# A change to a kernel

A Trainium2 kernel in raw Bass. Each change is traced through the code before it is run; then its result is given, and at the end why.

## The inputs

From the reference program:

~~~python
kernel_name = 'mk_decoder_postln_d1_seqx_r4_a0d5a2'
~~~

The reference program's inputs, by name, type and shape:

~~~text
x: float32 [4, 512, 512]
ctx_2048: float32 [4, 1024, 512]
mask_BxS2_bf1: bool [4, 1024]
L0_attn_q_proj: float32 [512, 512]
L0_attn_q_bias: float32 [512]
L0_attn_k_proj: float32 [512, 512]
L0_attn_k_bias: float32 [512]
L0_attn_v_proj: float32 [512, 512]
L0_attn_v_bias: float32 [512]
L0_attn_out_proj: float32 [512, 512]
L0_attn_out_bias: float32 [512]
L0_xattn_Wq: float32 [512, 512]
L0_xattn_Wk: float32 [512, 128]
L0_xattn_Wv: float32 [512, 128]
L0_xattn_Wo: float32 [512, 512]
L0_ffn_w_gate: float32 [2048, 512]
L0_ffn_w_up: float32 [2048, 512]
L0_ffn_w_down: float32 [512, 2048]
~~~

## The kernel

This version passes the check below. Parts that the changes do not touch are left out, as marked.

~~~python
import numpy as np
import concourse.bass as bass
from concourse import mybir
from contextlib import ExitStack
F32 = mybir.dt.float32
BF16 = mybir.dt.bfloat16
U8 = mybir.dt.uint8
ACT = mybir.ActivationFunctionType
ALU = mybir.AluOpType
AX = mybir.AxisListType
P = 128
B, S, D = 4, 512, 512
S2 = 1024
H, DH = 16, 32
G = 4
HPG = H // G
I = 2048
KT = D // P
NT = S // P
KVT = S2 // P
MI = I // P
EPS = 1e-5
SCALE = DH ** -0.5
MAGIC = 1.5 * 2.0 ** 23
# ... lines 25 to 27 left out
        def sb(name, shape, dt=F32):
            return ctx.enter_context(nc.sbuf_tensor("a_" + name, shape, dt))
        def sem(name):
            return ctx.enter_context(nc.semaphore("a_" + name))
# ... lines 32 to 35 left out
        ident = sb("ident", [P, P])
        eps = sb("eps", [P, 1])
# ... lines 38 to 50 left out
        stats = sb("stats", [P, B, 6])
        mean = sb("mean", [P, B])
        dif = sb("dif", [P, B])
        sq = sb("sq", [P, B])
        var = sb("var", [P, B])
        std = sb("std", [P, B])
        rstd = sb("rstd", [P, B])
# ... lines 58 to 61 left out
        consts_in = sem("consts_in")
# ... lines 63 to 74 left out
        var_ready = sem("var_ready")
        std_done = sem("std_done")
# ... lines 77 to 138 left out
            def project(i, b, first=False):
                for w in range(3):
                    n = 3 * b + w
                    if not first or n >= NRING:
                        pe.wait_ge(qkv_taken, 3 * B * i + n - NRING + 1)
                    for k in range(KT):
                        last = nc.tensor.matmul(slot(i, n), xT[:, k, b, :], w_qkv[:, k, w * D:(w + 1) * D],
                                                start=k == 0, stop=k == KT - 1)
                    last.then_inc(qkv_done, 1)
            def slot(i, n):
                return ps_qkv[n % 4][:]
            def transpose(i):
                for b in range(B):
                    pe.wait_ge(ctx_ready, B * i + b + 1)
                    if b or not (isinstance(i, int) and i == 0):
                        pe.wait_ge(t_taken, B * i + b)
                    for k in range(KT):
                        last = nc.tensor.transpose(ps_t[:, k * P:(k + 1) * P], cx[:, b, k * P:(k + 1) * P], ident[:])
                    last.then_inc(t_done, 1)
# ... lines 158 to 192 left out
            def link(ins):
                done[0] += 1
                ins.then_inc(step, 1)
                dve.wait_ge(step, start[0] + done[0])
# ... lines 197 to 286 left out
        for kind, n, at in (("T", 0, 2), ("T", 1, 4), ("T", 2, 6), ("T", 3, 7), ("Q", 0, 9), ("Q", 1, 11), ("Q", 2, 13),
                            ("Q", 3, 15), ("K", 0, 17), ("K", 1, 19), ("V", 0, 21), ("V", 1, 24)):
# ... lines 289 to 303 left out
def cross_attention(nc, A, x_sb):
    with ExitStack() as ctx:
        def sb(name, shape, dt=F32):
            return ctx.enter_context(nc.sbuf_tensor("c_" + name, shape, dt))
        def sem(name):
            return ctx.enter_context(nc.semaphore("c_" + name))
# ... lines 310 to 313 left out
        ident = sb("ident", [P, P])
        ident_b = sb("ident_b", [P, P], BF16)
        ones = sb("ones", [P, DH])
        eps = sb("eps", [P, 1])
# ... lines 318 to 346 left out
        stats = sb("stats", [P, NT, 6])
        mean = sb("mean", [P, NT])
        dif = sb("dif", [P, NT])
        sq = sb("sq", [P, NT])
        var = sb("var", [P, NT])
        std = sb("std", [P, NT])
        rstd = sb("rstd", [P, NT])
# ... lines 354 to 356 left out
        ps_job = ctx.enter_context(nc.psum_tensor("c_ps_job", [P, S], F32))
        consts_in = sem("consts_in")
# ... lines 359 to 361 left out
        small_set = sem("small_set")
# ... lines 363 to 373 left out
        job_done = sem("job_done")
        job_taken = sem("job_taken")
# ... lines 376 to 381 left out
        var_ready = sem("var_ready")
        std_done = sem("std_done")
# ... lines 384 to 400 left out
        def _(sp):
# ... lines 402 to 405 left out
            def load(b):
                sp.dma_start(ctxT[:], A["ctxT"][bass.ds(b, 1)].rearrange("o (k p) s -> p (o k) s", p=P)).then_inc(ctx_in, 16)
                src = x_sb[:].rearrange("p (t b) d -> p t b d", b=B)[:, :, bass.ds(b, 1), :].rearrange("p t o d -> p t (o d)")
                sp.dma_start(xcur[:], src).then_inc(ctx_in, 16)
            def stack(b, half):
                for q_dst, k_dst, q_parts, k_parts, done in ((q1, k1, (q_hi, q_hi, q_mid), (k_hi, k_mid, k_hi), stack1_in),
                                                             (q2, k2, (q_mid, q_hi, q_lo), (k_mid, k_lo, k_hi), stack2_in)):
                    for r in range(3):
                        rows = slice(32 * r, 32 * r + 32)
                        for j in range(HPG):
                            dst = q_dst[rows, half].rearrange("p (g j) s -> p g j s", j=HPG)[:, :, j, :]
                            sp.dma_start(dst, q_parts[r][32 * j:32 * j + 32, 2 * half:2 * half + 2, :]).then_inc(done[half], 16)
                        for g in range(2):
                            at = 32 * (2 * half + g)
# ... lines 420 to 437 left out
            def batch(b, last):
                later = not isinstance(b, int)
# ... lines 440 to 467 left out
        def _(pool):
            nc.gpsimd.memset(q2[96:128], 0.0).then_inc(q2_zeroed, 1)
            pool.wait_ge(q2_zeroed, 1)
            def batch(b, last):
                for n in range(BLOCKS):
                    u, kt, p = block_of(n)
                    if kt == 0:
                        continue
                    pool.wait_ge(exp_done, BLOCKS * b + n + 1)
                    to = acc[:, 2 * p:2 * p + 2, :]
                    p_new = probs[:, n % RING, :].rearrange("p (h s) -> p h s", h=2)
                    if kt == 1:
                        if p == 0 and (u or not isinstance(b, int) or b):
                            if u:
                                pool.wait_ge(job_done, job(b, last, ("den", u - 1, 0)) + 1)
                            else:
                                pool.wait_ge(job_done, NJ * b + PRE - NT)
                        old = probs[:, (n - 2) % RING, :].rearrange("p (h s) -> p h s", h=2)
                    else:
                        pool.wait_ge(summed, ADDS * b + add_of(n) - 2)
                        old = to
                    nc.gpsimd.tensor_tensor(to, old, p_new, ALU.add).then_inc(summed, 1)
# ... lines 490 to 494 left out
        def _(act):
# ... lines 496 to 516 left out
            def take_parts(b, kind, n, at):
# ... lines 518 to 521 left out
                scale = SCALE if kind == "Q" else 1.0
# ... lines 523 to 554 left out
            def batch(b, last):
                for n in range(BLOCKS):
                    act.wait_ge(s_done, BLOCKS * b + n + 1)
                    if n >= RING or not isinstance(b, int) or b:
                        old = n - RING
                        act.wait_ge(pv_done, G * KVT * b + old // 2 + 1)
                        act.wait_ge(summed, (ADDS * b + add_of(old)) if old >= 0 else ADDS * b + 0)
                    nc.scalar.activation(probs[:, n % RING, :], ps_s[n % 2][:], ACT.Exp).then_inc(exp_done, 1)
                    if n % BPU == 1 and n > BPU:
                        take_group(b, n // BPU - 1)
                    side(b, last, n)
                take_group(b, G - 1)
                if not last:
                    act.wait_ge(job_taken, job(b, last, ("V", 1, 0)) + 1)
                    take_v(b + 1)
                side(b, last, BLOCKS)
                act.wait_ge(var_ready, b + 1)
                nc.scalar.activation(std[:], var[:], ACT.Sqrt, bias=eps[:, 0:1], scale=1.0 / D).then_inc(std_done, 1)
# ... lines 573 to 578 left out
        def _(pe):
# ... lines 580 to 643 left out
            def batch(b, last):
                for n in range(BLOCKS):
                    u, kt, p = block_of(n)
                    half = u // 2
# ... lines 648 to 678 left out
        def _(dve):
            done, start = [0], [0]
            def link(ins):
                done[0] += 1
                ins.then_inc(step, 1)
                dve.wait_ge(step, start[0] + done[0])
# ... lines 685 to 715 left out
            def group(b, last, u):
                at = job(b, last, ("den", u, 0))
                dve.wait_ge(job_done, at + 1)
                nc.vector.reciprocal(rden[:], ps_job[:]).then_inc(job_taken, 1)
                dve.wait_ge(job_taken, at + 1)
                dve.wait_ge(pv_taken, G * b + u + 1)
                nc.vector.tensor_tensor(cT[:, u, :], cT[:, u, :], rden[:], ALU.mult).then_inc(group_ready, 1)
                dve.wait_ge(group_ready, G * b + u + 1)
            def norm(b, last):
                def x_of(t):
                    return x_sb[:, bass.ds(t * B + b, 1), :].rearrange("p o d -> p (o d)")
                for t in range(NT):
                    at = job(b, last, ("out", t, 0))
                    dve.wait_ge(job_done, at + 1)
                    nc.vector.tensor_tensor(y[:, t, :], ps_job[:], x_of(t), ALU.add).then_inc(job_taken, 1)
                    dve.wait_ge(job_taken, at + 1)
# ... lines 732 to 736 left out
                nc.vector.scalar_tensor_tensor(out=var[:], in0=sq[:], scalar=D / 4.0, in1=var[:], op0=ALU.mult,
                                               op1=ALU.add).then_inc(var_ready, 1)
                link(nc.vector.tensor_scalar(mean[:], mean[:], 0.5, None, ALU.mult))
                dve.wait_ge(std_done, b + 1)
                link(nc.vector.reciprocal(rstd[:], std[:]))
                for t in range(NT):
                    nc.vector.tensor_scalar(x_of(t), y[:, t, :], mean[:, t:t + 1], rstd[:, t:t + 1], ALU.subtract,
                                            ALU.mult).then_inc(x_ready, 1)
# ... lines 745 to 760 left out
            def batch(b, last):
                for n in range(BLOCKS + 1):
                    side(b, last, n)
                norm(b, last)
            dve.wait_ge(consts_in, 16 * 8)
            nc.vector.memset(eps[:], EPS).then_inc(small_set, 1)
            nc.vector.memset(ones[:], 1.0).then_inc(small_set, 1)
            nc.vector.tensor_scalar(mask_b[:], mask[:], -MASKED, MASKED, ALU.mult, ALU.add).then_inc(mask_ready, 1)
# ... lines 769 to 777 left out
            per = done[0]
            first = start[0] + per
# ... lines 780 to 786 left out
def quantize_weights(nc, A, w_sb, w_mean):
    with ExitStack() as ctx:
        def sb(name, shape, dt=F32):
            return ctx.enter_context(nc.sbuf_tensor("w_" + name, shape, dt))
        def sem(name):
            return ctx.enter_context(nc.semaphore("w_" + name))
        N = D * I // P
        raw = sb("raw", [P, 2, N])
        ones = sb("ones", [P, P])
        total = sb("total", [P, 3])
        rmean = sb("rmean", [P, 3])
        ps = ctx.enter_context(nc.psum_tensor("w_ps", [P, 512], F32))
# ... lines 799 to 806 left out
        block = ctx.enter_context(nc.Block())
        @block.sync
        def _(sp):
            for m, name in enumerate(("w_gate", "w_up", "w_down")):
                if m == 2:
                    sp.wait_ge(written, 1)
                sp.dma_start(raw[:, m % 2, :].rearrange("p (k n) -> p k n", n=A[name].shape[1]),
                             A[name].rearrange("(k p) n -> p k n", p=P)).then_inc(raw_in[m], 16)
# ... lines 815 to 820 left out
        def _(pe):
            pe.wait_ge(ones_set, 1)
            for m in range(3):
# ... lines 824 to 826 left out
                nc.tensor.matmul(ps[:, 0:1], ones[:], total[:, m:m + 1], start=True, stop=True).then_inc(totalled, 1)
        @block.vector
        def _(dve):
            nc.vector.memset(ones[:], 1.0).then_inc(ones_set, 1)
            for m in range(3):
                w = raw[:, m % 2, :]
                dve.wait_ge(totalled, m + 1)
                nc.vector.tensor_scalar(w_mean[:, m:m + 1], ps[:, 0:1], 1.0 / (D * I), EPS, ALU.mult,
                                        ALU.max).then_inc(mean_ready, 1)
                dve.wait_ge(mean_ready, m + 1)
                nc.vector.reciprocal(rmean[:, m:m + 1], w_mean[:, m:m + 1]).then_inc(clipped, 1)
                dve.wait_ge(clipped, 2 * m + 1)
                nc.vector.tensor_scalar(w, w, rmean[:, m:m + 1], 1.0, ALU.mult, ALU.min).then_inc(clipped, 1)
                dve.wait_ge(clipped, 2 * m + 2)
                nc.vector.tensor_scalar(w, w, -1.0, MAGIC, ALU.max, ALU.add).then_inc(biased, 1)
                dve.wait_ge(biased, m + 1)
                nc.vector.tensor_scalar(w_sb[m][:], w, MAGIC, None, ALU.subtract).then_inc(written, 1)
def feed_forward(nc, A, x_sb, w_sb, w_mean, out):
    with ExitStack() as ctx:
        def sb(name, shape, dt=F32):
# ... lines 847 to 1046 stand in the diff
            def link(ins):
# ... lines 1048 to 1163 stand in the diff
        self_attention(nc, A, x_sb)
        cross_attention(nc, A, x_sb)
        w_sb = [ctx.enter_context(nc.sbuf_tensor(f"w_{n}", [P, D * I // P], BF16)) for n in ("gate", "up", "down")]
        w_mean = ctx.enter_context(nc.sbuf_tensor("w_mean", [P, 3], F32))
        quantize_weights(nc, A, w_sb, w_mean)
        feed_forward(nc, A, x_sb, w_sb, w_mean, out)
def kernel(**inputs):
    import numpy as _np
    import concourse.bacc as _bacc
    from concourse import mybir as _mybir
    from concourse.bass_utils import run_bass_kernel_spmd as _run
    g = {k: _np.asarray(v) for k, v in inputs.items()}
    x = g["x"]
    arrays = {
        "xT_t": x.transpose(2, 0, 1).reshape(D, B, NT, P).transpose(2, 0, 1, 3),
        "x_t": x.reshape(B, NT, P, D).transpose(1, 2, 0, 3),
        "w_qkv": _np.concatenate([g[f"L0_attn_{n}_proj"].T for n in "qkv"], axis=1),
        "b_qkv": _np.concatenate([g[f"L0_attn_{n}_bias"] for n in "qkv"]),
        "w_out": g["L0_attn_out_proj"].T,
        "b_out": g["L0_attn_out_bias"],
        "ident": _np.eye(P, dtype=_np.float32),
# ... lines 1185 to 1191 left out
    q_ext = _np.zeros((32, H, S), bf16)
    k1_ext = _np.zeros((32, 2, S2), bf16)
    k2_ext = _np.zeros((32, 2, S2), bf16)
    of_query = parts(-slopes[:, None] * _np.arange(S, dtype=_np.float32))
# ... lines 1196 to 1204 left out
    had = _np.ones((1, 1), _np.float32)
    while len(had) < P:
        had = _np.block([[had, had], [had, -had]])
    arrays.update({
        "w_gate": g["L0_ffn_w_gate"].T, "w_up": g["L0_ffn_w_up"].T, "w_down": g["L0_ffn_w_down"].T, "had": had,
# ... lines 1210 to 1212 left out
        "ident_b": _np.eye(P, dtype=bf16), "q_ext": q_ext, "k1_ext": k1_ext, "k2_ext": k2_ext,
    })
    nc = _bacc.Bacc("TRN2", target_bir_lowering=False, num_devices=1)
    maps, A = {}, {}
    for name, a in arrays.items():
        a = _np.ascontiguousarray(a)
        maps["in_" + name] = a
        A[name] = nc.dram_tensor("in_" + name, a.shape, _mybir.dt.from_np(a.dtype), kind="ExternalInput").ap()
# ... lines 1221 to 1224 left out
~~~

## The check

Each version is built for the chip and then run in the instruction-level simulator with its race detector on. The run must end, and the outputs must be finite and agree with the reference within bounds. A version can fail by a data race, a semaphore race, a deadlock, NaN or inf, wrong values, a read of memory that it has not written, or a refusal by the build. The simulator fills memory that was never written with NaN and refuses most reads of bytes that still belong to an earlier tile.

## Change 1, to the kernel above

~~~diff
--- before.py
+++ after.py
@@ -847,200 +847,298 @@
             return ctx.enter_context(nc.sbuf_tensor("f_" + name, shape, dt))
         def sem(name):
             return ctx.enter_context(nc.semaphore("f_" + name))
+        TILES = NT * B
+        CH = I // D
         w_gate, w_up = (w_sb[m][:].rearrange("p (k n) -> p k n", k=KT) for m in range(2))
         w_down = w_sb[2][:].rearrange("p (m n) -> p m n", m=MI)
         ident = sb("ident", [P, P])
         ident_b = sb("ident_b", [P, P], BF16)
         had = sb("had", [P, P])
-        ones = sb("ones", [P, P])
         magic = sb("magic", [P, 1])
         eps = sb("eps", [P, 1])
+        minus_half = sb("minus_half", [P, 1])
+        half = sb("half", [P, 1])
+        one_dth = sb("one_dth", [P, 1])
         up_scale = sb("up_scale", [P, 1])
         down_scale = sb("down_scale", [P, 1])
-        amax = sb("amax", [P, NT])
-        inv = sb("inv", [P, NT])
-        rec = sb("rec", [P, NT])
-        rx = sb("rx", [P, NT])
-        xr = sb("xr", [P, D])
-        xq = sb("xq", [P, NT, D], BF16)
-        xqT = sb("xqT", [P, KT, S], BF16)
-        spread = sb("spread", [P, NT, P])
-        step_row = sb("step_row", [P, S])
-        gate = sb("gate", [P, 2, S])
-        act_g = sb("act_g", [P, 2, S])
-        hT = sb("hT", [P, MI, S])
-        ya = sb("ya", [P, 2, I])
-        yb = sb("yb", [P, 2, I])
-        ymax = sb("ymax", [P, NT])
-        yA = sb("yA", [P, NT])
-        yr = sb("yr", [P, NT])
-        ys = sb("ys", [P, NT])
-        yf = sb("yf", [P, NT])
-        yq = sb("yq", [P, 2, I], BF16)
-        yqT = sb("yqT", [P, 2, I], BF16)
-        z = sb("z", [P, NT, D])
-        res = sb("res", [P, NT, D])
-        stats = sb("stats", [P, NT, 6])
-        mean = sb("mean", [P, NT])
-        dif = sb("dif", [P, NT])
-        sq = sb("sq", [P, NT])
-        var = sb("var", [P, NT])
-        std = sb("std", [P, NT])
-        rstd = sb("rstd", [P, NT])
-        ps_big = ctx.enter_context(nc.psum_tensor("f_ps_big", [P, 4, S], F32))
-        ps_small = ctx.enter_context(nc.psum_tensor("f_ps_small", [P, S], F32))
-        ps_tr = ctx.enter_context(nc.psum_tensor("f_ps_tr", [P, I], BF16))
-        ps_down = ctx.enter_context(nc.psum_tensor("f_ps_down", [P, D], F32))
+        amax = sb("amax", [P, 2])
+        x_step = sb("x_step", [P, 2])
+        x_rec = sb("x_rec", [P, 2])
+        gate_scale = sb("gate_scale", [P, 2])
+        h_scale = sb("h_scale", [P, 2])
+        x_rounded = sb("x_rounded", [P, D])
+        xq = sb("xq", [P, 2, D], BF16)
+        xqT = sb("xqT", [P, 2, D], BF16)
+        act_g = sb("act_g", [P, 2, D])
+        h = sb("h", [P, 2, I])
+        mix_a = sb("mix_a", [P, I])
+        mix_b = sb("mix_b", [P, I])
+        mixed = sb("mixed", [P, 2, I])
+        hT = sb("hT", [P, I])
+        y_max = sb("y_max", [P, 2])
+        y_abs = sb("y_abs", [P, 2])
+        y_rec = sb("y_rec", [P, 2])
+        y_scale = sb("y_scale", [P, 2])
+        y_step = sb("y_step", [P, 2])
+        y_rounded = sb("y_rounded", [P, I])
+        yq = sb("yq", [P, I], BF16)
+        yqT = sb("yqT", [P, I], BF16)
+        z = sb("z", [P, 2, D])
+        res = sb("res", [P, 2, D])
+        stats = sb("stats", [P, 2, 6])
+        mean = sb("mean", [P, 2])
+        dif = sb("dif", [P, 2])
+        sq = sb("sq", [P, 2])
+        var = sb("var", [P, 2])
+        rstd = sb("rstd", [P, 2])
+        ps_g = ctx.enter_context(nc.psum_tensor("f_ps_g", [P, D], F32))
+        ps_u = ctx.enter_context(nc.psum_tensor("f_ps_u", [P, D], F32))
+        ps_y = ctx.enter_context(nc.psum_tensor("f_ps_y", [P, I], F32))
+        ps_job = [ctx.enter_context(nc.psum_tensor(f"f_ps_job{n}", [P, D], F32)) for n in range(2)]
         consts_in = sem("consts_in")
         small_set = sem("small_set")
         xq_ready = sem("xq_ready")
-        small_done = sem("small_done")
-        small_taken = sem("small_taken")
-        gu_done = sem("gu_done")
-        gate_scaled = sem("gate_scaled")
+        job_done = sem("job_done")
+        job_taken = sem("job_taken")
+        down_taken = sem("down_taken")
+        gate_done = sem("gate_done")
+        up_done = sem("up_done")
         silu_done = sem("silu_done")
         h_ready = sem("h_ready")
+        mix_v = sem("mix_v")
+        mix_p = sem("mix_p")
         had_done = sem("had_done")
-        had_taken = sem("had_taken")
-        mixed = sem("mixed")
-        mixed_last = sem("mixed_last")
-        y_scale_ready = sem("y_scale_ready")
-        y_biased = sem("y_biased")
+        scale_ready = sem("scale_ready")
+        y_rounded_ready = sem("y_rounded_ready")
         yq_ready = sem("yq_ready")
-        tr_done = sem("tr_done")
-        tr_taken = sem("tr_taken")
-        down_done = sem("down_done")
-        down_taken = sem("down_taken")
-        var_ready = sem("var_ready")
-        std_done = sem("std_done")
+        stats_ready = sem("stats_ready")
+        rstd_step = sem("rstd_step")
         res_ready = sem("res_ready")
-        stored = sem("stored")
+        stored = [sem(f"stored{n}") for n in range(2)]
         step = sem("step")
+        SMALL = 10
         block = ctx.enter_context(nc.Block())
+        LAST_TURNS = 2
+        def turns(engine, turn):
+            turn(0)
+            with engine.Fori(1, TILES // 2 - LAST_TURNS) as i:
+                turn(i)
+            for i in range(TILES // 2 - LAST_TURNS, TILES // 2):
+                turn(i)
+        FILL = 3
+        BANK = {"mixed": (0, 1, 0, 1), "x": (0,), "y": (1, 0), "down": (1,)}
+        def without_x(j):
+            return max(0, j - (TILES - 3)) if isinstance(j, int) else 0
+        def place(j, kind, n):
+            has_x = not isinstance(j, int) or j + 3 < TILES
+            return {"mixed": n, "x": 4, "y": 4 + has_x + n, "down": 6 + has_x}[kind]
+        def job_at(j, kind, n=0):
+            return FILL + 8 * j - without_x(j) + place(j, kind, n)
+        def taken_at(j, kind, n=0):
+            return FILL + 7 * j - without_x(j) + place(j, kind, n)
+        def bank(kind, n=0):
+            return ps_job[BANK[kind][n]]
         @block.sync
         def _(sp):
-            sp.dma_start(ident[:], A["ident"]).then_inc(consts_in, 16)
-            sp.dma_start(ident_b[:], A["ident_b"]).then_inc(consts_in, 16)
-            sp.dma_start(had[:], A["had"]).then_inc(consts_in, 16)
-            rows = out.rearrange("b (t p) d -> b p t d", p=P)
-            with sp.Fori(0, B) as b:
-                sp.wait_ge(res_ready, NT * b + NT)
-                sp.dma_start(rows[bass.ds(b, 1)].rearrange("o p t d -> p (o t) d"), res[:]).then_inc(stored, 16)
-            sp.wait_ge(stored, 16 * B)
+            with sp.Fori(0, NT) as t:
+                for b in range(B):
+                    p = b % 2
+                    sp.wait_ge(res_ready, B * t + b + 1)
+                    sp.dma_start(out[b].rearrange("(t p) d -> t p d", p=P)[bass.ds(t, 1)].rearrange("o p d -> p (o d)"),
+                                 res[:, p, :]).then_inc(stored[p], 16)
+            for p in range(2):
+                sp.wait_ge(stored[p], 16 * (TILES // 2))
         @block.gpsimd
         def _(pool):
-            with pool.Fori(0, B) as b:
-                for t in range(NT):
-                    pool.wait_ge(mixed, 6 * NT * b + 6 * t + 6)
-                    src = yb[:, t % 2, :].rearrange("p (two c) -> p two c", two=2)
-                    dst = ya[:, t % 2, :].rearrange("p (two c) -> p two c", two=2)
-                    nc.gpsimd.tensor_tensor(dst[:, 0], src[:, 0], src[:, 1], ALU.add).then_inc(mixed_last, 1)
-                    nc.gpsimd.tensor_tensor(dst[:, 1], src[:, 0], src[:, 1], ALU.subtract).then_inc(mixed_last, 1)
+            def stages(j, p):
+                pool.wait_ge(mix_v, 4 * j + 4)
+                if not isinstance(j, int) or j:
+                    pool.wait_ge(mix_p, 4 * j)
+                if not isinstance(j, int) or j >= 2:
+                    pool.wait_ge(job_done, job_at(j - 2, "mixed", 3) + 1)
+                for s in range(2):
+                    w = P << (2 + s)
+                    src, dst = (h[:, p, :], mix_b[:]) if s == 0 else (mix_b[:], mixed[:, p, :])
+                    if s:
+                        pool.wait_ge(mix_p, 4 * j + 2)
+                    src, dst = (v.rearrange("p (n two h) -> p n two h", two=2, h=w) for v in (src, dst))
+                    nc.gpsimd.tensor_tensor(dst[:, :, 0], src[:, :, 0], src[:, :, 1], ALU.add).then_inc(mix_p, 1)
+                    nc.gpsimd.tensor_tensor(dst[:, :, 1], src[:, :, 0], src[:, :, 1], ALU.subtract).then_inc(mix_p, 1)
+            def rstds(j, p):
+                pool.wait_ge(stats_ready, j + 1)
+                c = slice(p, p + 1)
+                n = [0]
+                def link(ins):
+                    n[0] += 1
+                    ins.then_inc(rstd_step, 1)
+                    pool.wait_ge(rstd_step, SMALL * j + n[0])
+                if not isinstance(j, int) or j >= 2:
+                    pool.wait_ge(res_ready, j - 1)
+                s = stats[:, p, :]
+                def small(out, a, b, op):
+                    link(nc.gpsimd.tensor_tensor(out, a, b, op))
+                small(dif[:, c], s[:, 1:2], s[:, 4:5], ALU.subtract)
+                small(dif[:, c], dif[:, c], half[:], ALU.mult)
+                small(sq[:, c], dif[:, c], dif[:, c], ALU.mult)
+                small(mean[:, c], s[:, 1:2], s[:, 4:5], ALU.add)
+                small(mean[:, c], mean[:, c], half[:], ALU.mult)
+                small(var[:, c], s[:, 2:3], s[:, 5:6], ALU.add)
+                small(var[:, c], var[:, c], one_dth[:], ALU.mult)
+                small(var[:, c], var[:, c], sq[:, c], ALU.add)
+                small(var[:, c], var[:, c], eps[:], ALU.add)
+                small(rstd[:, c], var[:, c], minus_half[:], ALU.pow)
+            def turn(i):
+                for p in range(2):
+                    j = 2 * i + p
+                    if not isinstance(i, int) or j + 1 < TILES:
+                        stages(j + 1, 1 - p)
+                    rstds(j, p)
+            pool.wait_ge(small_set, 5)
+            stages(0, 0)
+            turns(pool, turn)
         @block.scalar
         def _(act):
-            def batch(b):
-                for n in range(NT):
-                    act.wait_ge(small_done, (NT + 1) * b + n + 1)
-                    nc.scalar.copy(xqT[:, :, n * P:(n + 1) * P],
-                                   ps_small[:].bitcast(BF16)[:, 0:D].rearrange("p (k t) -> p k t", k=KT)).then_inc(small_taken, 1)
-                act.wait_ge(small_done, (NT + 1) * b + NT + 1)
-                nc.scalar.activation(step_row[:], ps_small[:], ACT.Copy, scale=w_mean[:, 0:1]).then_inc(small_taken, 1)
-                for m in range(MI):
-                    act.wait_ge(gate_scaled, MI * b + m + 1)
-                    if m >= 2 or not isinstance(b, int) or b:
-                        act.wait_ge(h_ready, MI * b + m - 1)
-                    nc.scalar.activation(act_g[:, m % 2, :], gate[:, m % 2, :], ACT.Silu).then_inc(silu_done, 1)
-                def take_had(t):
-                    act.wait_ge(had_done, NT * b + t + 1)
-                    if t >= 2 or not isinstance(b, int) or b:
-                        act.wait_ge(y_biased, NT * b + t - 1)
-                    nc.scalar.copy(ya[:, t % 2, :], ps_big[:].rearrange("p a c -> p (a c)")).then_inc(had_taken, 1)
-                def quant(t):
-                    act.wait_ge(y_scale_ready, NT * b + t + 1)
-                    nc.scalar.activation(yb[:, t % 2, :], ya[:, t % 2, :], ACT.Identity, bias=magic[:, 0:1],
-                                         scale=ys[:, t:t + 1]).then_inc(y_biased, 1)
-                def take_tr(t):
-                    act.wait_ge(tr_done, NT * b + t + 1)
-                    if t >= 2 or not isinstance(b, int) or b:
-                        act.wait_ge(down_done, NT * b + t - 1)
-                    nc.scalar.copy(yqT[:, t % 2, :], ps_tr[:]).then_inc(tr_taken, 1)
-                take_had(0)
-                take_had(1)
-                quant(0)
-                take_had(2)
-                take_tr(0)
-                quant(1)
-                take_had(3)
-                take_tr(1)
-                quant(2)
-                take_tr(2)
-                quant(3)
-                take_tr(3)
-                act.wait_ge(var_ready, b + 1)
-                nc.scalar.activation(std[:], var[:], ACT.Sqrt, bias=eps[:, 0:1], scale=1.0 / D).then_inc(std_done, 1)
-            act.wait_ge(small_set, 3)
-            batch(0)
-            with act.Fori(1, B) as b:
-                batch(b)
+            def take_x(j, p, at):
+                act.wait_ge(job_done, at + 1)
+                if not isinstance(j, int) or j >= 2:
+                    act.wait_ge(up_done, CH * (j - 1))
+                nc.scalar.copy(xqT[:, p, :], bank("x")[:].bitcast(BF16)[:, 0:D]).then_inc(job_taken, 1)
+            def silus(j, p, chunks=range(CH)):
+                for c in chunks:
+                    act.wait_ge(gate_done, CH * j + c + 1)
+                    if c >= 2 or not isinstance(j, int) or j:
+                        act.wait_ge(h_ready, CH * j + c - 1)
+                    nc.scalar.activation(act_g[:, c % 2, :], ps_g[:], ACT.Silu,
+                                         scale=gate_scale[:, p:p + 1]).then_inc(silu_done, 1)
+            def take_mixed(j):
+                for n in range(4):
+                    act.wait_ge(job_done, job_at(j, "mixed", n) + 1)
+                    if n == 0 and (not isinstance(j, int) or j):
+                        act.wait_ge(had_done, 4 * j)
+                    nc.scalar.copy(hT[:, n * D:(n + 1) * D], bank("mixed", n)[:]).then_inc(job_taken, 1)
+            def round_y(j, p):
+                act.wait_ge(scale_ready, j + 1)
+                if not isinstance(j, int) or j:
+                    act.wait_ge(yq_ready, j)
+                nc.scalar.activation(y_rounded[:], ps_y[:], ACT.Identity, bias=magic[:, 0:1],
+                                     scale=y_scale[:, p:p + 1]).then_inc(y_rounded_ready, 1)
+            def take_y(j):
+                for n in range(2):
+                    act.wait_ge(job_done, job_at(j, "y", n) + 1)
+                    if n == 0 and (not isinstance(j, int) or j):
+                        act.wait_ge(job_done, job_at(j - 1, "down") + 1)
+                    nc.scalar.copy(yqT[:, n * I // 2:(n + 1) * I // 2],
+                                   bank("y", n)[:].bitcast(BF16)).then_inc(job_taken, 1)
+            def turn(i):
+                for p in range(2):
+                    j = 2 * i + p
+                    some = not isinstance(i, int)
+                    take_mixed(j)
+                    if some or j + 3 < TILES:
+                        take_x(j + 3, 1 - p, job_at(j, "x"))
+                    if some or j + 2 < TILES:
+                        silus(j + 2, p, range(2))
+                    round_y(j, p)
+                    if some or j + 2 < TILES:
+                        silus(j + 2, p, range(2, CH))
+                    take_y(j)
+            act.wait_ge(small_set, 5)
+            for j in range(2):
+                take_x(j, j, j)
+                silus(j, j)
+            take_x(2, 0, 2)
+            turns(act, turn)
         @block.tensor
         def _(pe):
-            def batch(b):
-                later = not isinstance(b, int)
-                for n in range(NT):
-                    pe.wait_ge(xq_ready, NT * b + n + 1)
-                    if n or later:
-                        pe.wait_ge(small_taken, (NT + 1) * b + n)
+            def bank_free(j, kind, n=0):
+                if (kind, n) == ("mixed", 1):
+                    if not isinstance(j, int) or j:
+                        pe.wait_ge(down_taken, j)
+                elif (kind, n) == ("mixed", 0):
+                    pe.wait_ge(job_taken, taken_at(j, "mixed", 0))
+                else:
+                    before = {("mixed", 2): ("mixed", 0), ("mixed", 3): ("mixed", 1), ("x", 0): ("mixed", 2),
+                              ("y", 0): ("mixed", 3), ("y", 1): ("x", 0), ("down", 0): ("y", 0)}[kind, n]
+                    if before == ("x", 0) and isinstance(j, int) and j + 3 >= TILES:
+                        before = ("mixed", 2)
+                    pe.wait_ge(job_taken, taken_at(j, *before) + 1)
+            def transpose_x(j, p, segment=None):
+                pe.wait_ge(xq_ready, j + 1)
+                if segment is not None:
+                    bank_free(segment, "x")
+                elif j:
+                    pe.wait_ge(job_taken, j)
+                for k in range(KT):
+                    i = nc.tensor.transpose(bank("x")[:].bitcast(BF16)[:, k * P:(k + 1) * P],
+                                            xq[:, p, k * P:(k + 1) * P], ident_b[:])
+                i.then_inc(job_done, 1)
+            def project(j, p, at):
+                pe.wait_ge(job_taken, at + 1)
+                for c in range(CH):
+                    if c or not isinstance(j, int) or j:
+                        pe.wait_ge(silu_done, CH * j + c)
                     for k in range(KT):
-                        i = nc.tensor.transpose(ps_small[:].bitcast(BF16)[:, k * P:(k + 1) * P],
-                                                xq[:, n, k * P:(k + 1) * P], ident_b[:])
-                    i.then_inc(small_done, 1)
-                pe.wait_ge(small_taken, (NT + 1) * b + NT)
-                for n in range(NT):
-                    i = nc.tensor.matmul(ps_small[:, n * P:(n + 1) * P], spread[:, n, :], ident[:], start=True, stop=True)
-                i.then_inc(small_done, 1)
+                        i = nc.tensor.matmul(ps_g[:], xqT[:, p, k * P:(k + 1) * P], w_gate[:, k, c * D:(c + 1) * D],
+                                             start=k == 0, stop=k == KT - 1)
+                    i.then_inc(gate_done, 1)
+                    if c or not isinstance(j, int) or j:
+                        pe.wait_ge(h_ready, CH * j + c)
+                    for k in range(KT):
+                        i = nc.tensor.matmul(ps_u[:], xqT[:, p, k * P:(k + 1) * P], w_up[:, k, c * D:(c + 1) * D],
+                                             start=k == 0, stop=k == KT - 1)
+                    i.then_inc(up_done, 1)
+            def hadamard(j, p):
+                pe.wait_ge(mix_p, 4 * j + 4)
+                for n in range(4):
+                    bank_free(j, "mixed", n)
+                    for k in range(4):
+                        m = 4 * n + k
+                        i = nc.tensor.transpose(bank("mixed", n)[:, k * P:(k + 1) * P],
+                                                mixed[:, p, m * P:(m + 1) * P], ident[:])
+                    i.then_inc(job_done, 1)
+                    if n:
+                        blocks(j, n - 1)
+                blocks(j, 3)
+            def blocks(j, n):
+                pe.wait_ge(job_taken, taken_at(j, "mixed", n) + 1)
+                if n == 0 and (not isinstance(j, int) or j):
+                    pe.wait_ge(y_rounded_ready, j)
+                for k in range(4):
+                    m = 4 * n + k
+                    i = nc.tensor.matmul(ps_y[:, m * P:(m + 1) * P], hT[:, m * P:(m + 1) * P], had[:], start=True, stop=True)
+                i.then_inc(had_done, 1)
+            def down(j):
+                pe.wait_ge(yq_ready, j + 1)
+                for n in range(2):
+                    bank_free(j, "y", n)
+                    for k in range(MI // 2):
+                        m = MI // 2 * n + k
+                        i = nc.tensor.transpose(bank("y", n)[:].bitcast(BF16)[:, k * P:(k + 1) * P],
+                                                yq[:, m * P:(m + 1) * P], ident_b[:])
+                    i.then_inc(job_done, 1)
+                bank_free(j, "down")
                 for m in range(MI):
-                    if m >= 2:
-                        pe.wait_ge(h_ready, MI * b + m - 1)
-                    elif later:
-                        pe.wait_ge(had_taken, NT * b)
-                    for w, bank in ((w_gate, m % 2), (w_up, 2 + m % 2)):
-                        for k in range(KT):
-                            i = nc.tensor.matmul(ps_big[:, bank, :], w[:, k, m * P:(m + 1) * P], xqT[:, k, :],
-                                                 start=k == 0, stop=k == KT - 1)
-                    i.then_inc(gu_done, 1)
-                def hadamard(t):
-                    if t == 0:
-                        pe.wait_ge(h_ready, MI * b + MI)
-                    else:
-                        pe.wait_ge(had_taken, NT * b + t)
-                    for m in range(MI):
-                        i = nc.tensor.matmul(ps_big[:, m // 4, m % 4 * P:(m % 4 + 1) * P], hT[:, m, t * P:(t + 1) * P], had[:],
-                                             start=True, stop=True)
-                    i.then_inc(had_done, 1)
-                def transpose(t):
-                    pe.wait_ge(yq_ready, NT * b + t + 1)
-                    if t or later:
-                        pe.wait_ge(tr_taken, NT * b + t)
-                    for m in range(MI):
-                        i = nc.tensor.transpose(ps_tr[:, m * P:(m + 1) * P], yq[:, t % 2, m * P:(m + 1) * P], ident_b[:])
-                    i.then_inc(tr_done, 1)
-                def down(t):
-                    pe.wait_ge(tr_taken, NT * b + t + 1)
-                    if t or later:
-                        pe.wait_ge(down_taken, NT * b + t)
-                    for m in range(MI):
-                        i = nc.tensor.matmul(ps_down[:], yqT[:, t % 2, m * P:(m + 1) * P], w_down[:, m, :],
-                                             start=m == 0, stop=m == MI - 1)
-                    i.then_inc(down_done, 1)
-                for t in range(NT):
-                    hadamard(t)
-                for t in range(NT):
-                    transpose(t)
-                    down(t)
+                    if m % (MI // 2) == 0:
+                        pe.wait_ge(job_taken, taken_at(j, "y", m // (MI // 2)) + 1)
+                    i = nc.tensor.matmul(bank("down")[:], yqT[:, m * P:(m + 1) * P], w_down[:, m, :],
+                                         start=m == 0, stop=m == MI - 1)
+                i.then_inc(job_done, 1)
+            def turn(i):
+                for p in range(2):
+                    j = 2 * i + p
+                    some = not isinstance(i, int)
+                    hadamard(j, p)
+                    if some or j + 3 < TILES:
+                        transpose_x(j + 3, 1 - p, j)
+                    if some or j + 2 < TILES:
+                        project(j + 2, p, 2 if not some and j == 0 else taken_at(j - 1, "x"))
+                    down(j)
             pe.wait_ge(consts_in, 48)
-            batch(0)
-            with pe.Fori(1, B) as b:
-                batch(b)
+            for j in range(2):
+                transpose_x(j, j)
+                project(j, j, j)
+            transpose_x(2, 0)
+            turns(pe, turn)
         @block.vector
         def _(dve):
             done, start = [0], [0]
@@ -1048,116 +1146,117 @@
                 done[0] += 1
                 ins.then_inc(step, 1)
                 dve.wait_ge(step, start[0] + done[0])
-            def batch(b):
-                later = not isinstance(b, int)
-                def x_of(t):
-                    return x_sb[:, bass.ds(t * B + b, 1), :].rearrange("p o d -> p (o d)")
-                for t in range(NT):
-                    if t == 0 and later:
-                        dve.wait_ge(small_done, (NT + 1) * b)
-                    link(nc.vector.tensor_reduce(out=amax[:, t:t + 1], in_=x_of(t), axis=AX.X, op=ALU.max,
-                                                 apply_absolute_value=True))
-                    link(nc.vector.tensor_scalar(amax[:, t:t + 1], amax[:, t:t + 1], EPS, None, ALU.max))
-                    link(nc.vector.tensor_scalar(inv[:, t:t + 1], amax[:, t:t + 1], 1.0 / 128, None, ALU.mult))
-                    link(nc.vector.reciprocal(rec[:, t:t + 1], inv[:, t:t + 1]))
-                    link(nc.vector.tensor_scalar(xr[:], x_of(t), rec[:, t:t + 1], MAGIC, ALU.mult, ALU.add))
-                    link(nc.vector.tensor_scalar(spread[:, t, :], ones[:], inv[:, t:t + 1], None, ALU.mult))
-                    nc.vector.tensor_scalar(xq[:, t, :], xr[:], MAGIC, 127.0, ALU.subtract, ALU.min).then_inc(xq_ready, 1)
-                    dve.wait_ge(xq_ready, NT * b + t + 1)
-                link(nc.vector.tensor_scalar(rx[:], inv[:], up_scale[:, 0:1], None, ALU.mult))
-                dve.wait_ge(small_taken, (NT + 1) * b + NT + 1)
-                for m in range(MI):
-                    dve.wait_ge(gu_done, MI * b + m + 1)
-                    if m >= 2:
-                        dve.wait_ge(silu_done, MI * b + m - 1)
-                    nc.vector.tensor_tensor(gate[:, m % 2, :], ps_big[:, m % 2, :], step_row[:], ALU.mult).then_inc(gate_scaled, 1)
-                    if m:
-                        hidden(b, m - 1)
-                hidden(b, MI - 1)
-                def mix(t):
-                    dve.wait_ge(had_taken, NT * b + t + 1)
-                    for s in range(3):
-                        src, dst = ((ya, yb), (yb, ya), (ya, yb))[s]
-                        if s == 0 and (t >= 2 or later):
-                            dve.wait_ge(yq_ready, NT * b + t - 1)
-                        if s == 1:
-                            pass
-                        h = P << s
-                        a = src[:, t % 2, :].rearrange("p (n two h) -> p n two h", two=2, h=h)
-                        o = dst[:, t % 2, :].rearrange("p (n two h) -> p n two h", two=2, h=h)
-                        nc.vector.tensor_tensor(o[:, :, 0], a[:, :, 0], a[:, :, 1], ALU.add).then_inc(mixed, 1)
-                        nc.vector.tensor_tensor(o[:, :, 1], a[:, :, 0], a[:, :, 1], ALU.subtract).then_inc(mixed, 1)
-                        dve.wait_ge(mixed, 6 * NT * b + 6 * t + 2 * s + 2)
-                def scales(t):
-                    dve.wait_ge(mixed_last, 2 * NT * b + 2 * t + 2)
-                    c = slice(t, t + 1)
-                    link(nc.vector.tensor_reduce(out=ymax[:, c], in_=ya[:, t % 2, :], axis=AX.X, op=ALU.max,
-                                                 apply_absolute_value=True))
-                    link(nc.vector.tensor_scalar(yA[:, c], ymax[:, c], rx[:, c], EPS, ALU.mult, ALU.max))
-                    link(nc.vector.reciprocal(yr[:, c], yA[:, c]))
-                    link(nc.vector.tensor_scalar(yf[:, c], yA[:, c], down_scale[:, 0:1], None, ALU.mult))
-                    nc.vector.tensor_scalar(ys[:, c], yr[:, c], rx[:, c], 128.0, ALU.mult, ALU.mult).then_inc(y_scale_ready, 1)
-                def quant(t):
-                    dve.wait_ge(y_biased, NT * b + t + 1)
-                    if t >= 2 or later:
-                        dve.wait_ge(tr_done, NT * b + t - 1)
-                    nc.vector.tensor_scalar(yq[:, t % 2, :], yb[:, t % 2, :], MAGIC, 127.0, ALU.subtract,
-                                            ALU.min).then_inc(yq_ready, 1)
-                def residual(t):
-                    dve.wait_ge(down_done, NT * b + t + 1)
-                    nc.vector.scalar_tensor_tensor(out=z[:, t, :], in0=ps_down[:], scalar=yf[:, t:t + 1], in1=x_of(t),
-                                                   op0=ALU.mult, op1=ALU.add).then_inc(down_taken, 1)
-                    dve.wait_ge(down_taken, NT * b + t + 1)
-                    link(nc.vector.bn_stats(stats[:, t, :], z[:, t, :]))
-                mix(0)
-                mix(1)
-                scales(0)
-                quant(0)
-                mix(2)
-                scales(1)
-                quant(1)
-                residual(0)
-                mix(3)
-                scales(2)
-                quant(2)
-                residual(1)
-                scales(3)
-                quant(3)
-                residual(2)
-                residual(3)
-                link(nc.vector.tensor_tensor(mean[:], stats[:, :, 1], stats[:, :, 4], ALU.add))
-                link(nc.vector.tensor_tensor(dif[:], stats[:, :, 1], stats[:, :, 4], ALU.subtract))
-                link(nc.vector.tensor_tensor(sq[:], dif[:], dif[:], ALU.mult))
-                link(nc.vector.tensor_tensor(var[:], stats[:, :, 2], stats[:, :, 5], ALU.add))
-                nc.vector.scalar_tensor_tensor(out=var[:], in0=sq[:], scalar=D / 4.0, in1=var[:], op0=ALU.mult,
-                                               op1=ALU.add).then_inc(var_ready, 1)
-                link(nc.vector.tensor_scalar(mean[:], mean[:], 0.5, None, ALU.mult))
-                dve.wait_ge(std_done, b + 1)
-                link(nc.vector.reciprocal(rstd[:], std[:]))
-                if later:
-                    dve.wait_ge(stored, 16 * b)
-                for t in range(NT):
-                    nc.vector.tensor_scalar(res[:, t, :], z[:, t, :], mean[:, t:t + 1], rstd[:, t:t + 1], ALU.subtract,
-                                            ALU.mult).then_inc(res_ready, 1)
-                dve.wait_ge(res_ready, NT * b + NT)
-            def hidden(b, m):
-                dve.wait_ge(silu_done, MI * b + m + 1)
-                nc.vector.tensor_tensor(hT[:, m, :], ps_big[:, 2 + m % 2, :], act_g[:, m % 2, :], ALU.mult).then_inc(h_ready, 1)
-            nc.vector.memset(ones[:], 1.0).then_inc(small_set, 1)
+            def x_of(j):
+                return x_sb[:, bass.ds(j, 1), :].rearrange("p o d -> p (o d)") if not isinstance(j, int) else x_sb[:, j, :]
+            def quantize_x(j, p):
+                c = slice(p, p + 1)
+                if not isinstance(j, int) or j >= 2:
+                    dve.wait_ge(silu_done, CH * (j - 1))
+                link(nc.vector.tensor_reduce(out=amax[:, c], in_=x_of(j), axis=AX.X, op=ALU.max, apply_absolute_value=True))
+                link(nc.vector.tensor_scalar(x_step[:, c], amax[:, c], EPS, 1.0 / 128, ALU.max, ALU.mult))
+                link(nc.vector.reciprocal(x_rec[:, c], x_step[:, c]))
+                link(nc.vector.tensor_scalar(x_rounded[:], x_of(j), x_rec[:, c], MAGIC, ALU.mult, ALU.add))
+                link(nc.vector.tensor_scalar(gate_scale[:, c], x_step[:, c], w_mean[:, 0:1], None, ALU.mult))
+                if not isinstance(j, int) or j >= 2:
+                    dve.wait_ge(job_done, before_x(j))
+                nc.vector.tensor_scalar(xq[:, p, :], x_rounded[:], MAGIC, 127.0, ALU.subtract, ALU.min).then_inc(xq_ready, 1)
+                dve.wait_ge(xq_ready, j + 1)
+            def before_x(j):
+                if isinstance(j, int) and j - 2 < FILL:
+                    return j - 2 + 1
+                return job_at(j - 5, "x") + 1
+            def hidden(j, p, chunks=range(CH)):
+                for c in chunks:
+                    dve.wait_ge(silu_done, CH * j + c + 1)
+                    dve.wait_ge(up_done, CH * j + c + 1)
+                    if c == 0 and (not isinstance(j, int) or j >= 2):
+                        dve.wait_ge(mix_p, 4 * (j - 2) + 2)
+                    nc.vector.tensor_tensor(h[:, p, c * D:(c + 1) * D], ps_u[:], act_g[:, c % 2, :], ALU.mult).then_inc(h_ready, 1)
+                if chunks[-1] == CH - 1:
+                    dve.wait_ge(h_ready, CH * j + CH)
+                    link(nc.vector.tensor_scalar(h_scale[:, p:p + 1], x_step[:, p:p + 1], up_scale[:, 0:1], None, ALU.mult))
+            def stages(j, p):
+                for s in range(2):
+                    w = P << s
+                    src, dst = (h[:, p, :], mix_a[:]) if s == 0 else (mix_a[:], h[:, p, :])
+                    src, dst = (v.rearrange("p (n two h) -> p n two h", two=2, h=w) for v in (src, dst))
+                    nc.vector.tensor_tensor(dst[:, :, 0], src[:, :, 0], src[:, :, 1], ALU.add).then_inc(mix_v, 1)
+                    nc.vector.tensor_tensor(dst[:, :, 1], src[:, :, 0], src[:, :, 1], ALU.subtract).then_inc(mix_v, 1)
+                    dve.wait_ge(mix_v, 4 * j + 2 * s + 2)
+            def scales(j, p):
+                dve.wait_ge(had_done, 4 * j + 4)
+                c = slice(p, p + 1)
+                link(nc.vector.tensor_reduce(out=y_max[:, c], in_=ps_y[:], axis=AX.X, op=ALU.max, apply_absolute_value=True))
+                link(nc.vector.tensor_scalar(y_abs[:, c], y_max[:, c], h_scale[:, c], EPS, ALU.mult, ALU.max))
+                link(nc.vector.reciprocal(y_rec[:, c], y_abs[:, c]))
+                link(nc.vector.tensor_scalar(y_step[:, c], y_abs[:, c], down_scale[:, 0:1], None, ALU.mult))
+                nc.vector.tensor_scalar(y_scale[:, c], y_rec[:, c], h_scale[:, c], 128.0, ALU.mult, ALU.mult)\
+                    .then_inc(scale_ready, 1)
+            def quantize_y(j):
+                dve.wait_ge(y_rounded_ready, j + 1)
+                if not isinstance(j, int) or j:
+                    dve.wait_ge(job_done, job_at(j - 1, "y", 1) + 1)
+                nc.vector.tensor_scalar(yq[:], y_rounded[:], MAGIC, 127.0, ALU.subtract, ALU.min).then_inc(yq_ready, 1)
+            def residual(j, p):
+                dve.wait_ge(job_done, job_at(j, "down") + 1)
+                if not isinstance(j, int) or j >= 2:
+                    dve.wait_ge(res_ready, j - 1)
+                nc.vector.scalar_tensor_tensor(out=z[:, p, :], in0=bank("down")[:], scalar=y_step[:, p:p + 1],
+                                               in1=x_of(j), op0=ALU.mult, op1=ALU.add).then_inc(down_taken, 1)
+                dve.wait_ge(down_taken, j + 1)
+                nc.vector.bn_stats(stats[:, p, :], z[:, p, :]).then_inc(stats_ready, 1)
+            def norm(j, p):
+                dve.wait_ge(rstd_step, SMALL * j + SMALL)
+                if not isinstance(j, int) or j >= 2:
+                    dve.wait_ge(stored[p], (16 * ((j - p) // 2)) if isinstance(j, int) else 8 * (j - p))
+                nc.vector.tensor_scalar(res[:, p, :], z[:, p, :], mean[:, p:p + 1], rstd[:, p:p + 1], ALU.subtract,
+                                        ALU.mult).then_inc(res_ready, 1)
+            def turn(i):
+                if isinstance(i, int):
+                    start[0] += done[0]
+                else:
+                    start[0] = before_loop + PER_TURN * (i - 1)
+                done[0] = 0
+                for p in range(2):
+                    j = 2 * i + p
+                    some = not isinstance(i, int)
+                    if some or j + 1 < TILES:
+                        stages(j + 1, 1 - p)
+                    if some or j >= 1:
+                        norm(j - 1, 1 - p)
+                    scales(j, p)
+                    if some or j + 2 < TILES:
+                        hidden(j + 2, p, range(CH - 1))
+                    quantize_y(j)
+                    if some or j + 2 < TILES:
+                        hidden(j + 2, p, range(CH - 1, CH))
+                    if some or j + 4 < TILES:
+                        quantize_x(j + 4, p)
+                    residual(j, p)
             nc.vector.memset(magic[:], MAGIC).then_inc(small_set, 1)
             nc.vector.memset(eps[:], EPS).then_inc(small_set, 1)
-            dve.wait_ge(small_set, 3)
+            nc.vector.memset(minus_half[:], -0.5).then_inc(small_set, 1)
+            nc.vector.memset(half[:], 0.5).then_inc(small_set, 1)
+            nc.vector.memset(one_dth[:], 1.0 / D).then_inc(small_set, 1)
             link(nc.vector.tensor_scalar(up_scale[:], w_mean[:, 1:2], float(np.float32(1.0 / np.sqrt(I))), None, ALU.mult))
             link(nc.vector.tensor_scalar(down_scale[:], w_mean[:, 2:3], 1.0 / 128, None, ALU.mult))
-            start[0] += done[0]
-            done[0] = 0
-            batch(0)
-            per = done[0]
-            first = start[0] + per
-            with dve.Fori(1, B) as b:
-                start[0] = first + (b - 1) * per
-                done[0] = 0
-                batch(b)
+            quantize_x(0, 0)
+            quantize_x(1, 1)
+            hidden(0, 0)
+            stages(0, 0)
+            quantize_x(2, 0)
+            hidden(1, 1)
+            quantize_x(3, 1)
+            turn(0)
+            before_loop = start[0] + done[0]
+            PER_TURN = 2 * (4 + 1 + 5)
+            with dve.Fori(1, TILES // 2 - LAST_TURNS) as i:
+                turn(i)
+            assert done[0] == PER_TURN
+            start[0], done[0] = before_loop + PER_TURN * (TILES // 2 - LAST_TURNS - 1), 0
+            for i in range(TILES // 2 - LAST_TURNS, TILES // 2):
+                turn(i)
+            norm(TILES - 1, 1)
 def build(nc, A, out):
     with ExitStack() as ctx:
         x_sb = ctx.enter_context(nc.sbuf_tensor("x_sb", [P, NT * B, D], F32))
~~~

### Trace

1. The diff, in order.
- Hunk 1, buffers: `ones`, `spread`, `step_row`, `gate`, `ya`, `yb`, `std` go. Two-slot buffers `h`, `mixed`, `xq`, `xqT`, `z`, `res` and single ones `mix_a`, `mix_b`, `hT`, `y_rounded`, `yq`, `yqT` come in, with constants `minus_half`, `half`, `one_dth`. `ident`, `ident_b`, `had` stay.
- PSUM: `ps_g`, `ps_u`, `ps_y` [P, I], `ps_job[0..1]`.
- Semaphores: `job_done`, `job_taken`, `gate_done`, `up_done`, `mix_v`, `mix_p`, `stats_ready`, `rstd_step`, `stored[0..1]` are among the new ones; `consts_in` stays.
- Helpers: `turns`, `job_at`, `taken_at`, `bank`.
- Sync block: three constant loads and the per-batch store removed; a per-tile store loop added.
- GpSimd block: two butterfly stages and ten small layer-norm ops per tile, the last `ALU.pow`.
- Scalar block: PSUM copies, Silu from `ps_g`, rounding from `ps_y`.
- Tensor block: per-tile transposes and matmuls; `pe.wait_ge(consts_in, 48)` kept as context.
- Hunk 2, vector block: per-tile pipeline, five memsets, `dve.wait_ge(small_set, 3)` removed.

2. Space. PSUM: [P, 512] fp32 is 2 KiB, one bank. `ps_g` 1, `ps_u` 1, `ps_y` 8 KiB = 4, `ps_job` 2: 8 banks. The Trainium skill, page "PSUM — Partial Sum Buffer", gives 8 banks of 2 KiB per partition, so it fits exactly. SBUF per partition in KiB: `x_sb` 32, `w_sb` 3 × 16 = 48, `h` 16, `mixed` 16, `mix_a`, `mix_b`, `hT`, `y_rounded` 8 each = 32, `yq`, `yqT`, `z`, `res`, `act_g` 4 each = 20, `x_rounded`, `xq`, `xqT` 2 each = 6, constants under 2. About 172 KiB against about 208 usable.

3. Operands. GpSimd touches `h`, `mix_b`, `mixed`, `stats`, `dif`, `sq`, `mean`, `var`, `rstd` and the constants, all SBUF. `hidden` has one PSUM input, `ps_u[:]`; `residual` has one, `bank("down")[:]`. Each matmul output is at most 512 fp32 columns; `ps_y[:, m * P:(m + 1) * P]` stays inside bank m // 4. The bf16 view of a `ps_job` bank holds 1024 elements, and `down` transposes `MI // 2` = 8 blocks of 128 into it. Is `ALU.pow` legal in a GpSimd `tensor_tensor`? The Trainium skill does not say; this stays open as a chance of refusal.

4. The assertion `done[0] == PER_TURN`. Per p in a loop turn: `scales` has 4 links, the `hidden` call with the last chunk 1, `quantize_x` 5. That is 10, twice is 20, and `PER_TURN = 2 * (4 + 1 + 5)` = 20. `rstds` makes ten `small` calls against `SMALL = 10`. Both counts agree.

5. The removed sync lines. The old block began with `sp.dma_start(ident[:], A["ident"]).then_inc(consts_in, 16)` and the same for `ident_b` and `had`: 3 × 16 = 48. The new block begins at `with sp.Fori(0, NT) as t:` and holds only `sp.wait_ge(res_ready, B * t + b + 1)`, the store of `res[:, p, :]` with `.then_inc(stored[p], 16)`, and the final waits. Does another engine take over the loads? The GpSimd block has only `tensor_tensor`; the scalar block only `copy` and `activation`; the vector block no DMA. The two hunks cover lines 847 to 1046 and 1048 to 1163, and line 1047 is `def link(ins):`, so the whole of `feed_forward` is printed. `consts_in` occurs twice in the new text: `consts_in = sem("consts_in")` and `pe.wait_ge(consts_in, 48)`. The semaphore is `f_consts_in`, distinct by name from `a_consts_in` and `c_consts_in`. The passing version counted it from 0 to 48 with those three DMAs. Nothing increments it now, and `f_ident`, `f_ident_b`, `f_had` have no writer.

6. Which shows first, the missing increment or the unwritten bytes? The readers of `ident_b`, `ident` and `had` are the transposes in `transpose_x`, `hadamard`, `down` and the matmuls in `blocks`, all on the tensor engine and all after `pe.wait_ge(consts_in, 48)`, its first instruction in this block. With the semaphore at 0 none of them issues, so the unwritten constants are never read.

7. The other engines, run from the start.
- Vector: five memsets bring `small_set` to 5; two links bring `step` to 2; `quantize_x(0, 0)` brings `step` to 7 and `xq_ready` to 1; `quantize_x(1, 1)` brings them to 12 and 2. `hidden(0, 0)` then waits `silu_done` ≥ `CH * 0 + 0 + 1` = 1.
- Scalar: `act.wait_ge(small_set, 5)` passes; `take_x(0, 0, 0)` waits `job_done` ≥ 1, which only the tensor engine increments. No Silu runs, so `silu_done` stays 0.
- GpSimd: `small_set` ≥ 5 passes; `stages(0, 0)` waits `mix_v` ≥ 4, incremented by vector `stages(0, 0)`, which follows the blocked `hidden(0, 0)`.
- Sync: waits `res_ready` ≥ 1, incremented in `norm(0, 0)`, far behind the same block.
All five engines stand still, and the chain ends at `consts_in`.

8. Can a race come before the stall? Only the vector instructions of step 7 run. With `dve.wait_ge(small_set, 3)` gone, does one of them read a memset constant? They use `MAGIC` and `EPS` as immediates and read `w_mean`, `x_sb` and their own linked results; `magic`, `eps`, `half` are read on scalar and GpSimd behind `small_set` ≥ 5. `x_rounded` is single: tile 0 reads it in the `xq` write, tile 1 rewrites it after `dve.wait_ge(xq_ready, j + 1)`. `amax`, `x_step`, `x_rec` pass through `link`. `w_mean` is written in the preceding block, and the two lines forming `up_scale` and `down_scale` are unchanged context. These few instructions are ordered.

9. The pipeline behind the stall, briefly. Prologue jobs 0, 1, 2 are the x transposes, `FILL = 3`. Tile 0: mixed 3..6, x 7, y 8 and 9, down 10; `job_at(1, "mixed")` = 11. `down` is taken under `down_taken`, hence 7 per tile in `taken_at`. Middle, j = 5: mixed starts at 43, down is 50. Tail: j = 13 has no x job, so y is at 4 and 5, down at 6: 107 + 6 = 113; `job_at(14, "mixed")` = 3 + 112 − 1 = 114; `job_at(15, "down")` = 3 + 120 − 2 + 6 = 127, the last of 3 + 128 − 3 = 128 jobs. `stored[p]` reaches 16 × 8 = 128, matching `16 * (TILES // 2)`. The numbering holds, and this code is never reached.

10. Weighing. The wait on `consts_in` ≥ 48 has no increment on any schedule and blocks the tensor engine at once, with the other four engines behind it. The unwritten `ident`, `ident_b`, `had` lie behind that wait. A refusal of GpSimd `pow` would come earlier but is only possible, with no printed line to support it. The forecast is a deadlock at the start of `feed_forward`.

Verdict before the run: it deadlocks (chance of passing: 2 in 100).

### Result

The version deadlocked.

~~~text
DeadlockException: Deadlock detected!
simulate(): machine quiescent with 13 timeline(s) still parked — deadlock:
  The program has branches, so an instruction said to be still to come may never run.
  Core 0: PE is stuck at I-9054 (EventSemaphore, just before kernel.py:1072): f_consts_in (Sem158) is 0 and must be >= 48. Nothing found on this core adds to it.
  Core 0: ACT is stuck at I-8720 (TensorCopy, kernel.py:1005): f_job_done (Sem161) is 0 and must be >= 1. PE I-9058 (Matmult, kernel.py:1072) would add 1, but comes 4 instructions after I-9054, where PE is stuck; 63 more instructions would add to it.
  Core 0: PL is stuck at I-8403 (TensorTensor, kernel.py:965): f_mix_v 
~~~

## Trying a fix

Step 5 of the trace found it. The message's `f_consts_in` (Sem158) at 0 against 48 is `pe.wait_ge(consts_in, 48)`, left without the three sync DMAs of 16 each. ACT, parked on `f_job_done` at 0 against 1, follows from it; the PL line is cut after `f_mix_v`.

~~~diff
--- before.py
+++ after.py
@@ -941,4 +941,7 @@
         @block.sync
         def _(sp):
+            sp.dma_start(ident[:], A["ident"]).then_inc(consts_in, 16)
+            sp.dma_start(ident_b[:], A["ident_b"]).then_inc(consts_in, 16)
+            sp.dma_start(had[:], A["had"]).then_inc(consts_in, 16)
             with sp.Fori(0, NT) as t:
                 for b in range(B):
~~~

The three loads bring `consts_in` to exactly 3 × 16 = 48 and write `ident`, `ident_b` and `had` before the tensor engine reads them. They stand before the store loop, so no wait holds them back, and no buffer is added. The remaining risk is a second fault in the per-tile pipeline, which has never run past its first wait; its job counts and slot waits agree on paper, so a pass is likely. Chance of passing: 85 in 100.

The patched version passed the check.

The run confirms that the three restored loads let every engine finish with correct values and no race reported; the patched version was not run on a chip. It is a cure that adds no wait and gives up no part of the change. The same loads could be issued from the scalar block instead. One correction: "never run past its first wait" is false, since step 7 has the vector engine pass several waits in `quantize_x`.

## Why change 1 failed

The rule comes from the code: a wait ends only when its increments arrive, and here none was left. Before the change, the first three lines of the sync block supplied the whole count and wrote the constants that the tensor engine reads behind the wait. A chip would hang too (not run): the Trainium skill, "Debugging Trainium Hangs", lists unsatisfiable semaphore waits as a cause of hangs.

The trace in hindsight. The verdict before the run was right. Step 5 decided it, and steps 6 and 7 hold for the order of the stalls. The second fault, unwritten `ident`, `ident_b` and `had` (steps 5 and 6), is absent from the patched version, where the same three lines write them. Step 3's doubt over GpSimd `ALU.pow` is settled for the check: the build accepted it and the patched version keeps it; on a chip, not run. The stalls of steps 6 and 7 on PE and ACT match the message, and the GpSimd one matches as far as its line is printed, up to `f_mix_v`; the vector and sync stalls fall outside the printed part. The pass also bears out the numbering of step 9 in the simulator. Step 8 took the order of `w_mean` across blocks from unchanged context.

To carry over. When a change rewrites an engine's block in raw Bass, list every `then_inc` in the removed lines and check that each wait that survives, in any block, can still reach its count from the increments that remain or are added. Check likewise that each constant buffer that is still read still has a writer.
